# A change to a kernel

A Trainium2 kernel in raw Bass. Each change is traced through the code before it is run; then its result is given, and at the end why.

## The inputs

From the reference program:

~~~python
kernel_name = 'mk_adj_resnorm_d2_adj_64_5a3f1b'
~~~

The reference program's inputs, by name, type and shape:

~~~text
x: float32 [8, 3000, 64]
adj: float32 [8, 3000, 3000]
L0_gnn_kernel: float32 [4, 64, 16]
L0_gnn_attention_kernel: float32 [4, 64, 16]
L0_gnn_attention_kernel_2: float32 [4, 64, 16]
L0_gnn_bias: float32 [1, 1, 4, 16]
L1_gnn_Wm0: float32 [64, 64]
L1_gnn_Ws0: float32 [64, 64]
L1_gnn_b0: float32 [64]
L1_gnn_Wm1: float32 [64, 64]
L1_gnn_Ws1: float32 [64, 64]
L1_gnn_b1: float32 [64]
L1_gnn_Wm2: float32 [64, 64]
L1_gnn_Ws2: float32 [64, 64]
L1_gnn_b2: float32 [64]
~~~

## The kernel

This version passes the check below. Parts that the changes do not touch are left out, as marked.

~~~python
from contextlib import ExitStack
import concourse.bass as bass
from concourse import mybir
F32 = mybir.dt.float32
BF16 = mybir.dt.bfloat16
FP8 = mybir.dt.float8e4
U8 = mybir.dt.uint8
ALU = mybir.AluOpType
ACT = mybir.ActivationFunctionType
AX = mybir.AxisListType
B, N, F = 8, 3000, 64
H, D = 4, 16
HD = H * D
P = 125
T = N // P
CT = 4
C = CT * P
NC = N // C
PIECE = 2 * C
NJ = N // PIECE
BPP = PIECE // P
LAYERS = 3
PAIRS = H // 2
KS = 6 * D
KX = KS + 2
V = D + 1
# ... lines 27 to 47 stand in the diff
        def sb(name, shape, dt):
            return ctx.enter_context(nc.sbuf_tensor(name, shape, dt))
        def psum(name, shape, dt):
            return ctx.enter_context(nc.psum_tensor(name, shape, dt))
        def sem(name):
            return ctx.enter_context(nc.semaphore(name))
        AT = sb("AT", [P, T, N], U8)
        MT = sb("MT", [P, 2, T, C], BF16)
        FO = sb("FO", [KX, H, N], BF16)
        FS = sb("FS", [KS, 3, H, C], BF16)
        FQ = sb("FQ", [KX, 2, H, C], BF16)
        A32 = sb("A32", [P, 2, PIECE], F32)
        M16 = sb("M16", [P, 3, PIECE], BF16)
        E = sb("E", [128, 4, PIECE], F32)
        VA = sb("VA", [P, T, H, V], F32)
        OT = sb("OT", [128, C], F32)
        ON = sb("ON", [P, CT, H, V], F32)
# ... lines 65 to 71 stand in the diff
        shift = sb("shift", [P, H, 2], BF16)
        den = sb("den", [P, CT, H], F32)
        rden = sb("rden", [P, CT, H], F32)
        wqk = sb("wqk", [F, 2 * HD], F32)
        wv = sb("wv", [F, HD], F32)
        biasb = sb("biasb", [P, HD], F32)
        HT = sb("HT", [F + 1, N], F32)
        W3 = sb("W3", [F + 1, LAYERS, 2 * F], F32)
        floor = sb("floor", [P, LAYERS], F32)
        mean = sb("mean", [P, T], F32)
        var = sb("var", [P, T], F32)
        std = sb("std", [P, T], F32)
        rstd = sb("rstd", [P, T], F32)
        work = MT[:, :, :, :].rearrange("p a t c -> p (a t c)").bitcast(F32)
        TF = T * F
        X = work[:, 0:TF].rearrange("p (t f) -> p t f", f=F)
        HC = work[:, TF:2 * TF].rearrange("p (t f) -> p t f", f=F)
        SELF = work[:, 2 * TF:3 * TF].rearrange("p (t f) -> p t f", f=F)
        TMP = work[:, 3 * TF:4 * TF].rearrange("p (t f) -> p t f", f=F)
        M3 = work[:, 4 * TF:4 * TF + T * 3 * F // 2].bitcast(BF16).rearrange("p (t c) -> p t c", c=3 * F)
        assert 4 * TF + T * 3 * F // 2 <= T * C
        free = E[:, :, :].rearrange("p s c -> p (s c)")
        xin = free[0:P, 0:2 * CT * F].rearrange("p (s t f) -> p s t f", s=2, f=F)
        at = 2 * CT * F
        xT = free[0:F, at:at + 2 * C].rearrange("p (s c) -> p s c", s=2)
        at += 2 * C
        rest = free[:, at:at + C]
        at += C
        parts = free[:, at:at + 3 * C].bitcast(BF16).rearrange("p (s a c) -> p s a c", s=2, a=3)
        assert at + 3 * C <= 4 * PIECE and 2 * HD == 128
        pA = psum("pA", [128, 2, 512], F32)
        pB = psum("pB", [128, 2, 2, 512], F32)
        pO = psum("pO", [128, 512], F32)
# ... lines 105 to 110 stand in the diff
        w_turned = sem("w_turned")
        w_placed = sem("w_placed")
        x_in = [sem("x_in0"), sem("x_in1")]
        x_turned = sem("x_turned")
        x_sb = sem("x_sb")
        proj_full = sem("proj_full")
        val_full = sem("val_full")
        high_done = sem("high_done")
        val_done = sem("val_done")
        rest_done = sem("rest_done")
        mid_done = sem("mid_done")
        parts_done = sem("parts_done")
        scr_out = [sem("scr_out0"), sem("scr_out1")]
        fo_in = sem("fo_in")
        fs_in = sem("fs_in")
        a_in = [sem("a_in0"), sem("a_in1")]
        m16_ready = sem("m16_ready")
        fq_ready = sem("fq_ready")
        sn_full = sem("sn_full")
# ... lines 130 to 137 stand in the diff
        sx_full = sem("sx_full")
        exp_done = sem("exp_done")
        pv_done = sem("pv_done")
        ot_done = sem("ot_done")
        fin = sem("fin")
        x_res = sem("x_res")
        ln = sem("ln")
        std_done = sem("std_done")
        x1_done = sem("x1_done")
# ... lines 147 to 155 left out
        add_done = sem("add_done")
        y_done = sem("y_done")
        y_out = sem("y_out")
        passed = sem("passed")
        x_v = x.rearrange("b (t p) f -> b p t f", p=P)
        out_v = out.rearrange("b (t p) f -> b p t f", p=P)
        adj_v = adj.rearrange("b (t p) (j c) -> b t j p c", p=P, c=PIECE)
        scr_v = scratch.rearrange("a p n -> p a n")
        id_p = ident[0:P, 0:P]
# ... lines 165 to 177 stand in the diff
        @block.sync
        def _(sp):
            for dst, src in ((wqk[:, 0:HD], att1), (wqk[:, HD:2 * HD], att2), (wv[:, :], kernel)):
                sp.dma_start(dst.rearrange("f (h d) -> f h d", h=H), src.rearrange("h f d -> f h d")
                             ).then_inc(w_loaded, 16)
            sp.dma_start(biasb[:, :], bias.rearrange("a b h d -> (a b h d)").partition_broadcast(P)
                         ).then_inc(w_loaded, 16)
            for l in range(LAYERS):
                sp.dma_start(SELF[0:F, l, :], ws[l]).then_inc(w_loaded, 16)
                sp.dma_start(TMP[0:F, l, :], wm[l]).then_inc(w_loaded, 16)
            sp.wait_ge(consts, N_CONST)
            for l in range(LAYERS):
# ... lines 190 to 196 stand in the diff
            def load_queries(k, slot):
                for g in range(6):
                    sp.dma_start(FS[D * g:D * g + D, slot, :, :],
                                 scratch[PART_S[g], 0:HD, bass.ds(k * C, C)].rearrange(
# ... lines 201 to 209 stand in the diff
                apart(sp)
# ... lines 211 to 217 stand in the diff
                    if c + 2 < NC:
                        load_x(b, c + 2)
                for s in scr_out:
                    sp.wait_ge(s, (b + 1) * (16 * NC // 2))
                apart(sp)
                for g in range(6):
                    sp.dma_start(FO[D * g:D * g + D, :, :],
                                 scratch[PART_O[g], HD:2 * HD, :].rearrange("(h d) n -> d h n", h=H)
                                 ).then_inc(fo_in, 16)
# ... lines 227 to 234 stand in the diff
                apart(sp)
                sp.wait_ge(at_done, (b + 1) * T)
                apart(sp)
                sp.dma_start(X, x_v[b]).then_inc(x_res, 16)
                sp.wait_ge(y_done, b + 2)
                apart(sp)
                sp.dma_start(out_v[b], HC).then_inc(y_out, 16)
                sp.wait_ge(y_out, (b + 1) * 16)
                apart(sp)
        @block.tensor
        def _(pe):
            mm = nc.tensor.matmul
            pe.wait_ge(ident_step, 3)
            pe.wait_ge(w_loaded, 16 * (4 + 3 * LAYERS))
            for l in range(LAYERS):
                for o, w in ((0, SELF), (F, TMP)):
                    last = nc.tensor.transpose(pA[0:F, 0, 2 * F * l + o:2 * F * l + o + F], w[0:F, l, :],
                                               ident[0:F, 0:F])
            last.then_inc(w_turned, 1)
            pe.wait_ge(w_placed, 1)
            def prologue(b):
                for c in range(NC + 1):
# ... lines 257 to 263 stand in the diff
                                                       id_p)
# ... lines 265 to 274 stand in the diff
                            last = mm(pB[0:P, 1, d % 2, F * t:F * t + F], xT[:, d % 2, P * t:P * t + P],
                                      wv[:, :], start=True, stop=True)
                        last.then_inc(val_full, 1)
# ... lines 278 to 353 stand in the diff
                for g in range(NC + 1):
                    if g < NC:
                        if g >= 2:
                            pe.wait_ge(ht_done, n * NC + g - 1)
                        apart(pe)
                        for t in range(CT):
                            last = nc.tensor.transpose(pA[0:F, g % 2, P * t:P * t + P], HC[:, CT * g + t, :],
                                                       id_p)
                        last.then_inc(ht_full, 1)
                    if g >= 1:
                        d = g - 1
                        pe.wait_ge(ht_done, n * NC + d + 1)
                        if d >= 2:
                            pe.wait_ge(m3_done, n * NC + d - 1)
                            pe.wait_ge(self_done, n * NC + d - 1)
                        for t in range(CT):
                            q = C * d + P * t
                            last = mm(wx[d % 2][0:P, 2 * F * t:2 * F * t + 2 * F], HT[:, q:q + P],
                                      W3[:, l, :], start=True, stop=True)
                        last.then_inc(wx_full, 1)
                pe.wait_ge(m3_done, (n + 1) * NC)
                apart(pe)
                for t in range(T):
                    if t % 2 == 0 and t >= 8:
                        pe.wait_ge(acc_done, n * (T // 2) + t // 2 - 3)
                        apart(pe)
                    for i in range(T):
                        last = mm(pAcc[0:P, t // 2 % 4, 3 * F * (t % 2):3 * F * (t % 2) + 3 * F],
                                  AT[:, i, P * t:P * t + P].bitcast(FP8), M3[:, i, :],
                                  start=(i == 0), stop=(i == T - 1))
                    if t % 2:
# ... lines 385 to 395 stand in the diff
        def _(dve):
            v = nc.vector
# ... lines 398 to 403 stand in the diff
            v.memset(floor[:, LAYERS - 1:LAYERS], NEG).then_inc(consts, 1)
# ... lines 405 to 416 stand in the diff
                    v.tensor_tensor(rest, pB[:, 0, c % 2, 0:C], parts[:, c % 2, 0, :], ALU.subtract
                                    ).then_inc(rest_done, 1)
                    dve.wait_ge(rest_done, n)
                    v.tensor_copy(parts[:, c % 2, 1, :], rest).then_inc(mid_done, 1)
                    dve.wait_ge(mid_done, n)
                    v.tensor_tensor(parts[:, c % 2, 2, :], rest, parts[:, c % 2, 1, :], ALU.subtract
                                    ).then_inc(parts_done, 1)
# ... lines 424 to 483 stand in the diff
                v.tensor_tensor(X, X, first_in, ALU.add).then_inc(ln, 1)
                dve.wait_ge(ln, n + 1)
                v.tensor_reduce(mean[:, :], X, AX.X, ALU.add).then_inc(ln, 1)
                dve.wait_ge(ln, n + 2)
                v.tensor_scalar(mean[:, :], mean[:, :], 1.0 / F, None, ALU.mult).then_inc(ln, 1)
                dve.wait_ge(ln, n + 3)
                v.tensor_tensor(X, X, bc(mean), ALU.subtract).then_inc(ln, 1)
                dve.wait_ge(ln, n + 4)
                v.tensor_tensor(TMP, X, X, ALU.mult).then_inc(ln, 1)
                dve.wait_ge(ln, n + 5)
                v.tensor_reduce(var[:, :], TMP, AX.X, ALU.add).then_inc(ln, 1)
                dve.wait_ge(ln, n + 6)
                v.tensor_scalar(var[:, :], var[:, :], 1.0 / F, EPS, ALU.mult, ALU.add).then_inc(ln, 1)
                dve.wait_ge(std_done, m)
                v.reciprocal(rstd[:, :], std[:, :]).then_inc(ln, 1)
                dve.wait_ge(ln, n + 8)
                v.tensor_tensor(dst, X, bc(rstd), ALU.mult).then_inc(done, 1)
            def layer(b, l):
                n = b * LAYERS + l
                for g in range(NC):
                    q = slice(CT * g, CT * g + CT)
                    wxm = wx[g % 2][0:P, :].rearrange("p (t c) -> p t c", t=CT)[:, :, F:2 * F]
                    dve.wait_ge(self_done, n * NC + g + 1)
                    if g >= 1:
                        dve.wait_ge(m3_done, n * NC + g)
                    v.tensor_tensor(TMP[:, q, :], wxm, M3[:, q, 0:F], ALU.subtract).then_inc(m3_step, 1)
                    dve.wait_ge(m3_step, (n * NC + g) * 2 + 1)
                    v.tensor_copy(M3[:, q, F:2 * F], TMP[:, q, :]).then_inc(m3_step, 1)
                    dve.wait_ge(m3_step, (n * NC + g) * 2 + 2)
                    v.tensor_tensor(M3[:, q, 2 * F:3 * F], TMP[:, q, :], M3[:, q, F:2 * F], ALU.subtract
                                    ).then_inc(m3_done, 1)
                for q in range(T // 2):
                    m = n * (T // 2) + q + 1
                    dve.wait_ge(acc_full, m)
                    v.tensor_reduce(TMP[:, 2 * q:2 * q + 2, :],
                                    pAcc[0:P, q % 4, 0:6 * F].rearrange("p (t a f) -> p t f a", t=2, a=3),
                                    AX.X, ALU.add).then_inc(acc_done, 1)
                    dve.wait_ge(acc_done, m)
                    v.tensor_tensor(HC[:, 2 * q:2 * q + 2, :], TMP[:, 2 * q:2 * q + 2, :],
# ... lines 523 to 535 stand in the diff
                with dve.Fori(0, LAYERS) as l:
                    layer(b, l)
                dve.wait_ge(x1_done, b + 1)
                dve.wait_ge(hc_ready, (b + 1) * (LAYERS + 1))
                layernorm(b * 16 + 8, b * 2 + 2, HC, HC, y_done)
        @block.scalar
        def _(act):
            cp = nc.scalar.copy
            act.wait_ge(consts, N_CONST)
            act.wait_ge(w_turned, 1)
            cp(W3[0:F, :, :], pA[0:F, 0, 0:2 * F * LAYERS].rearrange("p (l c) -> p l c", l=LAYERS)
               ).then_inc(w_placed, 1)
# ... lines 548 to 603 stand in the diff
                    if g < NC:
                        act.wait_ge(ht_full, n * NC + g + 1)
                        cp(HT[0:F, C * g:C * g + C], pA[0:F, g % 2, 0:C]).then_inc(ht_done, 1)
                    if g >= 1:
                        d = g - 1
                        q = slice(CT * d, CT * d + CT)
                        w = wx[d % 2][0:P, :].rearrange("p (t c) -> p t c", t=CT)
                        act.wait_ge(wx_full, n * NC + d + 1)
                        cp(M3[:, q, 0:F], w[:, :, F:2 * F])
# ... lines 613 to 622 stand in the diff
                with act.Fori(0, LAYERS) as l:
                    layer(b, l)
                root(b * 16 + 8, 1)
        @block.gpsimd
        def _(pool):
            g = nc.gpsimd
            g.memset(ident[:, :], 0.0).then_inc(ident_step, 1)
            pool.wait_ge(ident_step, 1)
            g.affine_select(out=ident[:, :], in_=ident[:, :], compare_op=ALU.not_equal, fill=1.0, base=0,
                            pattern=[[-1, 128]], channel_multiplier=1).then_inc(ident_step, 1)
# ... lines 633 to 666 stand in the diff
_INS = ["x", "adj", "L0_gnn_kernel", "L0_gnn_attention_kernel", "L0_gnn_attention_kernel_2", "L0_gnn_bias",
        "L1_gnn_Wm0", "L1_gnn_Ws0", "L1_gnn_b0", "L1_gnn_Wm1", "L1_gnn_Ws1", "L1_gnn_b1",
        "L1_gnn_Wm2", "L1_gnn_Ws2", "L1_gnn_b2"]
def kernel(**inputs):
    import concourse.bacc as bacc
    import numpy as np
    from concourse.bass_utils import run_bass_kernel_spmd
    nc = bacc.Bacc("TRN2", target_bir_lowering=False, num_devices=1, dynamic_dma_scratch_size=1024)
    arrays, args = {}, {}
    for name in _INS:
        a = np.ascontiguousarray(inputs[name])
        arrays[f"in_{name}"] = a
        args[name] = nc.dram_tensor(f"in_{name}", a.shape, mybir.dt.from_np(a.dtype), kind="ExternalInput").ap()
    out = nc.dram_tensor("out_0", (B, N, F), F32, kind="ExternalOutput").ap()
# ... lines 681 to 686 left out
~~~

## The check

Each version is built for the chip and then run in the instruction-level simulator with its race detector on. The run must end, and the outputs must be finite and agree with the reference within bounds. A version can fail by a data race, a semaphore race, a deadlock, NaN or inf, wrong values, a read of memory that it has not written, or a refusal by the build. The simulator fills memory that was never written with NaN and refuses most reads of bytes that still belong to an earlier tile.

## Change 1, to the kernel above

~~~diff
--- before.py
+++ after.py
@@ -27,21 +27,43 @@
 UNITS = CT * NJ * H
 assert UNITS == T * PAIRS
 PIECES = CT * NJ
-LAG = 3
+LAG = 5
 BIG = 2.0 ** 35
 ONE8 = 56.0
 EPS = 1e-5
 NEG = -3.0e38
 PART_S = (0, 0, 1, 1, 0, 2)
 PART_O = (0, 1, 0, 1, 2, 0)
-def region_plan():
-    plan = [(4 * p + 1, "mask", p) for p in range(PIECES)]
-    plan += [(12 * t + 14, "shift", t) for t in range(CT)]
+def turn_plan():
+    plan = [(4 * p + 1, "mask", p, 0) for p in range(PIECES)]
+    for t in range(CT):
+        step = (t + 1) * NJ * H + 4
+        plan.append((step % UNITS, "shift", t, step // UNITS))
+    plan.append((LAG + 5, "result", 0, 2))
     return sorted(plan)
-PLAN = region_plan()
-MISC_A, MISC_B = len(PLAN), 1
-MISC_GRAPH = NC * (MISC_A + MISC_B)
-TURN_OF = {(kind, i): n for n, (_, kind, i) in enumerate(PLAN)}
+PLAN = turn_plan()
+assert PLAN[-1][1:] == ("mask", PIECES - 1, 0)
+def back(k, n):
+    return k - n if isinstance(k, int) else (k[0], k[1] - n)
+def exists(k):
+    return not isinstance(k, int) or 0 <= k < NC
+def slot(k, n):
+    return k % n if isinstance(k, int) else (k[0] + k[1] % n) % n
+def upto(b, k, per, i):
+    if isinstance(k, int):
+        return b * (NC * per) + (k * per + i)
+    return (b * NC + k[0]) * per + (k[1] * per + i)
+def upto_b(b, k, per, i):
+    if isinstance(k, int):
+        return (b * NC + k) * per + i
+    return (b * NC + k[0]) * per + (k[1] * per + i)
+def first_tile(k):
+    return k * CT if isinstance(k, int) else k[0] * CT + k[1] * CT
+def plan_of(k):
+    return [t for t in PLAN if exists(back(k, t[3]))]
+def unit_b(k, x):
+    c, u = (back(k, 1), x) if x >= 0 else (back(k, 2), x + UNITS)
+    return (c, u) if exists(c) else (None, -1)
 def build(nc, x, adj, kernel, att1, att2, bias, wm, ws, bb, out):
     scratch = nc.dram_tensor("scratch", (3, 2 * HD, N), BF16, kind="Internal").ap()
     with ExitStack() as ctx:
@@ -65,7 +87,7 @@
         H0 = sb("H0", [P, T, HD], F32)
         ident = sb("ident", [128, 128], F32)
         ident16 = sb("ident16", [128, 128], BF16)
-        cm = sb("cm", [P, H, NJ], F32)
+        cm = sb("cm", [P, 2, H, NJ], F32)
         mx = sb("mx", [P, H], F32)
         sh = sb("sh", [P, H], F32)
         sh2 = sb("sh2", [P, H], F32)
@@ -105,6 +127,7 @@
         misc = psum("misc", [128, 512], F32)
         misc16 = misc[:, :].bitcast(BF16).rearrange("p (b c) -> p b c", c=128)
         pAcc = pB[:, :, :, :].rearrange("p a b c -> p (a b) c")
+        wx = (pB[:, 0, 0, :], pB[:, 0, 1, :])
         w_loaded = sem("w_loaded")
         consts = sem("consts")
         ident_step = sem("ident_step")
@@ -130,8 +153,8 @@
         max_done = sem("max_done")
         stat = sem("stat")
         shift_done = sem("shift_done")
-        misc_full = sem("misc_full")
-        misc_done = sem("misc_done")
+        turned = {"mask": sem("mask_turned"), "shift": sem("shift_turned"), "result": sem("result_turned")}
+        placed = {"mask": sem("mask_placed"), "shift": sem("shift_placed"), "result": sem("result_placed")}
         at_done = sem("at_done")
         sm_full = sem("sm_full")
         relu_done = sem("relu_done")
@@ -165,13 +188,17 @@
         id16 = ident16[0:P, 0:P]
         def banks(ap):
             return ap.rearrange("p (a c) -> p a c", a=2)
-        def chunks(b, k):
-            return b * NC + k
-        def turns(b, k):
-            if isinstance(k, int) and k == 0:
-                return b * MISC_GRAPH
-            return b * MISC_GRAPH + k * (MISC_A + MISC_B) - MISC_B
-        N_CONST = 7
+        def bank_a(k, u):
+            alone = isinstance(k, int) and k == 0
+            return (pA[:, :, :], pB[:, 0, :, :], pB[:, 1, :, :])[u % 3 if alone else 0]
+        def last_chunk(k):
+            return isinstance(k, int) and k == NC - 1
+        def bank_b(k, u):
+            return (pB[:, 0, :, :], pB[:, 1, :, :], pA[:, :, :])[u % 3 if last_chunk(k) else u % 2]
+        PER_CHUNK = {"mask": PIECES, "shift": CT, "result": 1}
+        def nth(b, k, kind, i):
+            return upto(b, k, PER_CHUNK[kind], i + 1)
+        N_CONST = 8
         def apart(eng):
             eng.sem_inc(passed, 1)
         block = ctx.enter_context(nc.Block())
@@ -190,7 +217,7 @@
                 sp.dma_start(W3[F:F + 1, l, 0:F], bb[l].unsqueeze(0)).then_inc(w_loaded, 16)
             def load_x(b, c):
                 if c >= 2:
-                    sp.wait_ge(x_turned, chunks(b, c) - 1)
+                    sp.wait_ge(x_turned, upto(b, c, 1, -1))
                     apart(sp)
                 sp.dma_start(xin[:, c % 2, :, :], x_v[b, :, CT * c:CT * c + CT, :]
                              ).then_inc(x_in[c % 2], 16)
@@ -201,9 +228,9 @@
                                      "(h d) n -> d h n", h=H)).then_inc(fs_in, 16)
             def load_rows(b, k):
                 for p in range(PIECES):
-                    sp.wait_ge(m16_ready, chunks(b, k) * PIECES + p + 1)
+                    sp.wait_ge(m16_ready, upto(b, k, PIECES, p + 1))
                     apart(sp)
-                    sp.dma_start(A32[:, p % 2, :], adj_v[b, k * CT + p // NJ, p % NJ]
+                    sp.dma_start(A32[:, p % 2, :], adj_v[b, first_tile(k) + p // NJ, p % NJ]
                                  ).then_inc(a_in[p % 2], 16)
             with sp.Fori(0, B) as b:
                 sp.wait_ge(y_done, b + 1)
@@ -211,7 +238,7 @@
                 load_x(b, 0)
                 load_x(b, 1)
                 for c in range(NC):
-                    sp.wait_ge(parts_done, chunks(b, c) + 1)
+                    sp.wait_ge(parts_done, upto(b, c, 1, 1))
                     apart(sp)
                     sp.dma_start(scr_v[:, :, C * c:C * c + C], parts[:, c % 2, :, :]
                                  ).then_inc(scr_out[c % 2], 16)
@@ -227,8 +254,12 @@
                 load_queries(0, 0)
                 load_rows(b, 0)
                 load_queries(1, 1)
-                with sp.Fori(1, NC - 1) as k:
-                    load_rows(b, k)
+                load_rows(b, 1)
+                load_queries(2, 2)
+                with sp.Fori(2, NC - 1) as k:
+                    load_rows(b, (k, 0))
+                    sp.wait_ge(sm_full, upto(b, (k, -1), UNITS, 0))
+                    apart(sp)
                     load_queries(k + 1, (k + 1) % 3)
                 load_rows(b, NC - 1)
                 sp.wait_ge(relu_done, (b + 1) * (NC * UNITS))
@@ -257,7 +288,7 @@
                     if c < NC:
                         pe.wait_ge(x_in[c % 2], (b * (NC // 2) + c // 2 + 1) * 16)
                         if c >= 2:
-                            pe.wait_ge(x_sb, chunks(b, c) - 1)
+                            pe.wait_ge(x_sb, upto(b, c, 1, -1))
                         apart(pe)
                         for t in range(CT):
                             last = nc.tensor.transpose(pA[0:F, c % 2, P * t:P * t + P], xin[:, c % 2, t, :],
@@ -265,10 +296,10 @@
                         last.then_inc(x_turned, 1)
                     if c >= 1:
                         d = c - 1
-                        pe.wait_ge(x_sb, chunks(b, d) + 1)
+                        pe.wait_ge(x_sb, upto(b, d, 1, 1))
                         if d >= 2:
-                            pe.wait_ge(rest_done, chunks(b, d) - 1)
-                            pe.wait_ge(val_done, chunks(b, d) - 1)
+                            pe.wait_ge(rest_done, upto(b, d, 1, -1))
+                            pe.wait_ge(val_done, upto(b, d, 1, -1))
                         mm(pB[:, 0, d % 2, 0:C], wqk[:, :], xT[:, d % 2, :], start=True, stop=True
                            ).then_inc(proj_full, 1)
                         for t in range(CT):
@@ -278,76 +309,90 @@
             def scores_a(b, k, u):
                 t, j, h = u // (NJ * H), u // H % NJ, u % H
                 if u == 0:
-                    pe.wait_ge(fs_in, (chunks(b, k) + 1) * 96)
-                pe.wait_ge(max_done, chunks(b, k) * UNITS + u + 1)
+                    pe.wait_ge(fs_in, upto(b, k, 96, 96))
+                if not (isinstance(k, int) and k == 0):
+                    pe.wait_ge(max_done, upto(b, k, UNITS, u + 1))
+                elif u >= 3:
+                    pe.wait_ge(max_done, upto(b, k, UNITS, u - 1))
                 for a in range(2):
-                    last = mm(pA[0:P, a, 0:C], FS[:, k % 3, h, P * t:P * t + P],
+                    last = mm(bank_a(k, u)[0:P, a, 0:C], FS[:, slot(k, 3), h, P * t:P * t + P],
                               FO[0:KS, h, PIECE * j + C * a:PIECE * j + C * a + C], start=True, stop=True)
                 last.then_inc(sn_full, 1)
-            def turn(b, k, kind, i):
-                n = turns(b, k) + TURN_OF[kind, i]
-                pe.wait_ge(misc_done, n + 1)
+            def turn(b, k, n):
+                plan = plan_of(k)
+                _, kind, i, ago = plan[n]
+                if n > 0:
+                    _, before, j, c = plan[n - 1]
+                    pe.wait_ge(placed[before], nth(b, back(k, c), before, j))
+                elif not (isinstance(k, int) and k == 0):
+                    _, before, j, c = plan_of(back(k, 1))[-1]
+                    pe.wait_ge(placed[before], nth(b, back(k, 1 + c), before, j))
                 if kind == "mask":
-                    pe.wait_ge(m16_ready, chunks(b, k) * PIECES + i + 3)
+                    pe.wait_ge(m16_ready, upto(b, k, PIECES, i + 3))
                     for s in range(BPP):
                         last = nc.tensor.transpose(misc16[0:P, s, 0:P], M16[:, i % 3, P * s:P * s + P], id16)
-                else:
-                    pe.wait_ge(shift_done, chunks(b, k) * CT + i + 1)
+                elif kind == "shift":
+                    pe.wait_ge(shift_done, nth(b, back(k, ago), "shift", i))
                     for h in range(H):
                         last = nc.tensor.transpose(misc16[KS:KX, h, 0:P], shift[:, h, :], id16)
-                last.then_inc(misc_full, 1)
+                else:
+                    pe.wait_ge(ot_done, nth(b, back(k, ago), "result", i))
+                    apart(pe)
+                    for t in range(CT):
+                        last = nc.tensor.transpose(misc[0:P, 128 * t:128 * t + 128], OT[:, P * t:P * t + P],
+                                                   ident[:, :])
+                last.then_inc(turned[kind], 1)
             def scores_b(b, k, u):
                 i, pair = u // PAIRS, u % PAIRS
-                pe.wait_ge(exp_done, chunks(b, k) * UNITS + u + 1)
+                if not last_chunk(k) or u < 2:
+                    pe.wait_ge(exp_done, upto_b(b, k, UNITS, u + 1))
+                elif u == 2:
+                    pe.wait_ge(max_done, upto(b, NC, UNITS, 1))
+                else:
+                    pe.wait_ge(exp_done, upto_b(b, k, UNITS, u))
                 for a in range(2):
                     h = 2 * pair + a
-                    last = mm(pB[0:P, u % 2, a, 0:C], FO[0:KS, h, P * i:P * i + P], FS[:, k % 3, h, :],
+                    last = mm(bank_b(k, u)[0:P, a, 0:C], FO[0:KS, h, P * i:P * i + P], FS[:, slot(k, 3), h, :],
                               start=True, stop=True)
                 last.then_inc(sm_full, 1)
             def exponent_b(b, k, u):
                 i, pair = u // PAIRS, u % PAIRS
                 if u == 0:
-                    pe.wait_ge(fq_ready, chunks(b, k) + 1)
-                    pe.wait_ge(misc_done, turns(b, k + 1) + 1)
-                pe.wait_ge(relu_done, chunks(b, k) * UNITS + u + 1)
+                    pe.wait_ge(fq_ready, upto(b, k, 1, 1))
+                    pe.wait_ge(placed["shift"], nth(b, k, "shift", CT - 1))
+                pe.wait_ge(relu_done, upto_b(b, k, UNITS, u + 1))
                 for a in range(2):
                     h = 2 * pair + a
-                    last = mm(pB[0:P, u % 2, a, 0:C], FO[0:KX, h, P * i:P * i + P], FQ[:, k % 2, h, :],
+                    last = mm(bank_b(k, u)[0:P, a, 0:C], FO[0:KX, h, P * i:P * i + P], FQ[:, slot(k, 2), h, :],
                               start=False, stop=True, skip_group_check=True)
                 last.then_inc(sx_full, 1)
             def values_b(b, k, i):
-                pe.wait_ge(exp_done, chunks(b, k) * UNITS + 2 * i + 4)
+                pe.wait_ge(exp_done, upto_b(b, k, UNITS, 2 * i + 4))
+                if i == 0 and not (isinstance(k, int) and k == 0):
+                    pe.wait_ge(ot_done, upto(b, k, 1, 0))
                 for h in range(H):
                     last = mm(pO[32 * h:32 * h + V, 0:C], VA[:, i, h, :],
                               E[0:P, (2 * i + h // 2) % 4, C * (h % 2):C * (h % 2) + C],
                               start=(i == 0), stop=(i == T - 1))
                 last.then_inc(pv_done, 1)
-            def region(b, k, a, bb_):
-                lag = LAG if a and bb_ else 0
-                plan = list(PLAN) if a else []
-                for s in range(UNITS + (4 if bb_ else 0)):
-                    if bb_ and s < UNITS:
-                        scores_b(b, k - 1, s)
-                    if a and 0 <= s - lag < UNITS:
-                        scores_a(b, k, s - lag)
-                    if bb_ and 1 <= s <= UNITS:
-                        exponent_b(b, k - 1, s - 1)
-                    if bb_ and s >= 4 and s % 2 == 0:
-                        values_b(b, k - 1, (s - 4) // 2)
-                    while plan and plan[0][0] == s - lag:
-                        turn(b, k, *plan.pop(0)[1:])
-                for _, kind, i in plan:
-                    turn(b, k, kind, i)
-                if bb_:
-                    pe.wait_ge(ot_done, (chunks(b, k - 1) + 1) * H)
-                    n = turns(b, k) + (MISC_A if a else 0)
-                    pe.wait_ge(misc_done, n + 1)
-                    apart(pe)
-                    for t in range(CT):
-                        last = nc.tensor.transpose(misc[0:P, 128 * t:128 * t + 128], OT[:, P * t:P * t + P],
-                                                   ident[:, :])
-                    last.then_inc(misc_full, 1)
-            wx = (pO, misc)
+            def body(b, k, steps=UNITS):
+                plan = plan_of(k)
+                n = 0
+                for r in range(steps):
+                    c, u = unit_b(k, r - LAG - 2)
+                    if c is not None:
+                        exponent_b(b, c, u)
+                    c, u = unit_b(k, r - LAG - 5)
+                    if c is not None and u % 2 == 0:
+                        values_b(b, c, u // 2)
+                    if exists(k) and r < UNITS:
+                        scores_a(b, k, r)
+                    while n < len(plan) and plan[n][0] == r:
+                        turn(b, k, n)
+                        n += 1
+                    c, u = unit_b(k, r - LAG)
+                    if c is not None:
+                        scores_b(b, c, u)
             def layer(b, l):
                 n = b * LAYERS + l
                 pe.wait_ge(hc_ready, b * (LAYERS + 1) + l + 1)
@@ -385,11 +430,15 @@
                         last.then_inc(acc_full, 1)
             with pe.Fori(0, B) as b:
                 prologue(b)
+                pe.wait_ge(rest_done, upto(b, NC, 1, 0))
+                pe.wait_ge(val_done, upto(b, NC, 1, 0))
                 pe.wait_ge(fo_in, (b + 1) * 96)
-                region(b, 0, True, False)
-                with pe.Fori(1, NC) as k:
-                    region(b, k, True, True)
-                region(b, NC, False, True)
+                body(b, 0)
+                body(b, 1)
+                with pe.Fori(2, NC) as k:
+                    body(b, (k, 0))
+                body(b, NC)
+                body(b, NC + 1, LAG + 6)
                 with pe.Fori(0, LAYERS) as l:
                     layer(b, l)
         @block.vector
@@ -398,6 +447,7 @@
             v.memset(FO[KS:KX, :, :], 1.0).then_inc(consts, 1)
             v.memset(VA[:, :, :, :], 1.0).then_inc(consts, 1)
             v.memset(OT[:, :], 0.0).then_inc(consts, 1)
+            v.memset(pO[:, :], 0.0).then_inc(consts, 1)
             v.memset(W3[:, :, :], 0.0).then_inc(consts, 1)
             v.memset(HT[F:F + 1, :], 1.0).then_inc(consts, 1)
             v.memset(floor[:, 0:LAYERS - 1], 0.0).then_inc(consts, 1)
@@ -405,12 +455,11 @@
             dve.sem_inc(max_done, 1)
             dve.sem_inc(y_done, 1)
             dve.sem_inc(exp_done, 2)
-            dve.sem_inc(misc_done, 1)
             dve.sem_inc(m16_ready, 2)
             dve.wait_ge(consts, N_CONST)
             def prologue(b):
                 for c in range(NC):
-                    n = chunks(b, c) + 1
+                    n = upto(b, c, 1, 1)
                     dve.wait_ge(high_done, n)
                     if c >= 1:
                         dve.wait_ge(parts_done, n - 1)
@@ -424,60 +473,73 @@
             def maximum_a(b, k, u):
                 p, h = u // H, u % H
                 if h == 0:
-                    dve.wait_ge(m16_ready, chunks(b, k) * PIECES + p + 3)
-                dve.wait_ge(sn_full, chunks(b, k) * UNITS + u + 1)
+                    dve.wait_ge(m16_ready, upto(b, k, PIECES, p + 3))
+                dve.wait_ge(sn_full, upto(b, k, UNITS, u + 1))
                 apart(dve)
-                v.tensor_tensor_reduce(pA[0:P, :, 0:C], pA[0:P, :, 0:C], banks(M16[:, p % 3, :]), 1.0, NEG,
-                                       ALU.add, ALU.max, cm[:, h, p % NJ:p % NJ + 1]).then_inc(max_done, 1)
-            def shifts_a(b, k, t):
-                n = (chunks(b, k) * CT + t) * 4
-                dve.wait_ge(max_done, chunks(b, k) * UNITS + (t + 1) * NJ * H + 1)
-                v.tensor_reduce(mx[:, :], cm[:, :, :], AX.X, ALU.max).then_inc(stat, 1)
-                dve.wait_ge(stat, n + 1)
-                v.tensor_scalar(sh2[:, :], mx[:, :], -1.25, None, ALU.mult).then_inc(stat, 1)
-                dve.wait_ge(stat, n + 2)
-                v.scalar_tensor_tensor(out=sh[:, :], in0=mx[:, :], scalar=-0.25, op0=ALU.mult,
-                                       in1=sh2[:, :], op1=ALU.min).then_inc(stat, 1)
-                dve.wait_ge(stat, n + 3)
-                v.tensor_copy(shift[:, :, 0], sh[:, :]).then_inc(stat, 1)
-                dve.wait_ge(stat, n + 4)
-                v.tensor_tensor(shift[:, :, 1], sh[:, :], shift[:, :, 0], ALU.subtract
-                                ).then_inc(shift_done, 1)
+                pu = bank_a(k, u)[0:P, :, 0:C]
+                v.tensor_tensor_reduce(pu, pu, banks(M16[:, p % 3, :]), 1.0, NEG,
+                                       ALU.add, ALU.max, cm[:, p // NJ % 2, h, p % NJ:p % NJ + 1]).then_inc(max_done, 1)
+            def shift_step(b, k, t, i):
+                n = nth(b, k, "shift", t) * 4 - 4
+                if i == 0:
+                    dve.wait_ge(max_done, upto(b, k, UNITS, (t + 1) * NJ * H + 1))
+                    v.tensor_reduce(mx[:, :], cm[:, t % 2, :, :], AX.X, ALU.max).then_inc(stat, 1)
+                else:
+                    dve.wait_ge(stat, n + i)
+                if i == 1:
+                    v.tensor_scalar(sh2[:, :], mx[:, :], -1.25, None, ALU.mult).then_inc(stat, 1)
+                if i == 2:
+                    v.scalar_tensor_tensor(out=sh[:, :], in0=mx[:, :], scalar=-0.25, op0=ALU.mult,
+                                           in1=sh2[:, :], op1=ALU.min).then_inc(stat, 1)
+                if i == 3:
+                    v.tensor_copy(shift[:, :, 0], sh[:, :]).then_inc(stat, 1)
+                if i == 4:
+                    v.tensor_tensor(shift[:, :, 1], sh[:, :], shift[:, :, 0], ALU.subtract
+                                    ).then_inc(shift_done, 1)
             def relu_b(b, k, u):
                 if u == 0:
-                    dve.wait_ge(misc_done, turns(b, k + 1) + 1)
-                dve.wait_ge(sm_full, chunks(b, k) * UNITS + u + 1)
+                    dve.wait_ge(placed["mask"], nth(b, k, "mask", PIECES - 1))
+                dve.wait_ge(sm_full, upto(b, k, UNITS, u + 1))
                 i = u // PAIRS
-                v.scalar_tensor_tensor(out=pB[0:P, u % 2, :, 0:C], in0=pB[0:P, u % 2, :, 0:C], scalar=0.0,
-                                       op0=ALU.max, in1=MT[:, k % 2, i, :].unsqueeze(1).broadcast_to([P, 2, C]),
+                pu = bank_b(k, u)[0:P, :, 0:C]
+                v.scalar_tensor_tensor(out=pu, in0=pu, scalar=0.0, op0=ALU.max,
+                                       in1=MT[:, slot(k, 2), i, :].unsqueeze(1).broadcast_to([P, 2, C]),
                                        op1=ALU.add).then_inc(relu_done, 1)
-            def finish_b(b, k, n):
-                f = chunks(b, k) * 5
-                h0 = H0[:, bass.ds(k * CT, CT), :]
+            def finish_step(b, k, i):
+                h0 = H0[:, bass.ds(first_tile(k), CT), :]
                 h04 = h0.rearrange("p t (h d) -> p t h d", h=H)
-                dve.wait_ge(misc_done, n + 2)
-                v.tensor_scalar(den[:, :, :], ON[:, :, :, D], 1e-30, None, ALU.max).then_inc(fin, 1)
-                dve.wait_ge(fin, f + 1)
-                v.reciprocal(rden[:, :, :], den[:, :, :]).then_inc(fin, 1)
-                dve.wait_ge(fin, f + 2)
-                v.tensor_tensor(h04, ON[:, :, :, 0:D], rden[:, :, :].unsqueeze(3).broadcast_to([P, CT, H, D]),
-                                ALU.mult).then_inc(fin, 1)
-                dve.wait_ge(fin, f + 3)
-                v.tensor_tensor(h0, h0, biasb[:, :].unsqueeze(1).broadcast_to([P, CT, HD]), ALU.add
-                                ).then_inc(fin, 1)
-                dve.wait_ge(fin, f + 4)
-                v.tensor_scalar(h0, h0, 0.0, None, ALU.max).then_inc(fin, 1)
-            def region(b, k, a, bb_):
-                lag = LAG if a and bb_ else 0
-                for s in range(UNITS + lag):
-                    if a and 0 <= s - lag < UNITS:
-                        maximum_a(b, k, s - lag)
-                        if (s - lag + 1) % (NJ * H) == 0:
-                            shifts_a(b, k, (s - lag) // (NJ * H))
-                    if bb_ and s < UNITS:
-                        relu_b(b, k - 1, s)
-                if bb_:
-                    finish_b(b, k - 1, turns(b, k) + (MISC_A if a else 0))
+                if i == 0:
+                    dve.wait_ge(placed["result"], nth(b, k, "result", 0))
+                    v.tensor_scalar(den[:, :, :], ON[:, :, :, D], 1e-30, None, ALU.max).then_inc(fin, 1)
+                else:
+                    dve.wait_ge(fin, upto(b, k, 5, i))
+                if i == 1:
+                    v.reciprocal(rden[:, :, :], den[:, :, :]).then_inc(fin, 1)
+                if i == 2:
+                    v.tensor_tensor(h04, ON[:, :, :, 0:D],
+                                    rden[:, :, :].unsqueeze(3).broadcast_to([P, CT, H, D]),
+                                    ALU.mult).then_inc(fin, 1)
+                if i == 3:
+                    v.tensor_tensor(h0, h0, biasb[:, :].unsqueeze(1).broadcast_to([P, CT, HD]), ALU.add
+                                    ).then_inc(fin, 1)
+                if i == 4:
+                    v.tensor_scalar(h0, h0, 0.0, None, ALU.max).then_inc(fin, 1)
+            def body(b, k, steps=UNITS):
+                for r in range(steps):
+                    since, t = (r + 1) % (NJ * H), (r + 1) // (NJ * H) - 1
+                    c = k if t >= 0 else back(k, 1)
+                    small = [2 * since - 1, 2 * since] if since <= 2 and exists(c) else []
+                    if exists(k) and r < UNITS:
+                        maximum_a(b, k, r)
+                    if small and small[0] >= 1 and r < UNITS:
+                        shift_step(b, c, t % CT, small[0])
+                    c2, u = unit_b(k, r - LAG)
+                    if c2 is not None:
+                        relu_b(b, c2, u)
+                    if small and r < UNITS:
+                        shift_step(b, c, t % CT, small[1])
+                    if 0 <= r - LAG - 6 < 5 and exists(back(k, 2)):
+                        finish_step(b, back(k, 2), r - LAG - 6)
             def layernorm(n, m, first_in, dst, done):
                 def bc(s):
                     return s[:, :].unsqueeze(2).broadcast_to([P, T, F])
@@ -523,13 +585,14 @@
                                     SELF[:, 2 * q:2 * q + 2, :], ALU.add).then_inc(add_done, 1)
                 dve.wait_ge(add_done, (n + 1) * (T // 2))
                 v.tensor_scalar(HC, HC, floor[:, bass.ds(l, 1)], None, ALU.max).then_inc(hc_ready, 1)
-            wx = (pO, misc)
             with dve.Fori(0, B) as b:
                 prologue(b)
-                region(b, 0, True, False)
-                with dve.Fori(1, NC) as k:
-                    region(b, k, True, True)
-                region(b, NC, False, True)
+                body(b, 0)
+                body(b, 1)
+                with dve.Fori(2, NC) as k:
+                    body(b, (k, 0))
+                body(b, NC)
+                body(b, NC + 1, LAG + 11)
                 dve.wait_ge(x_res, (b + 1) * 16)
                 dve.wait_ge(fin, (b + 1) * (5 * NC))
                 layernorm(b * 16, b * 2 + 1, H0[:, :, :], HC, hc_ready)
@@ -548,56 +611,55 @@
             def prologue(b):
                 for c in range(NC + 1):
                     if c < NC:
-                        act.wait_ge(x_turned, chunks(b, c) + 1)
+                        act.wait_ge(x_turned, upto(b, c, 1, 1))
                         if c >= 2:
-                            act.wait_ge(val_full, chunks(b, c) - 1)
+                            act.wait_ge(val_full, upto(b, c, 1, -1))
                         cp(xT[:, c % 2, :], pA[0:F, c % 2, 0:C]).then_inc(x_sb, 1)
                     if c >= 1:
                         d = c - 1
-                        act.wait_ge(proj_full, chunks(b, d) + 1)
+                        act.wait_ge(proj_full, upto(b, d, 1, 1))
                         if d >= 2:
                             act.wait_ge(scr_out[d % 2], (b * (NC // 2) + d // 2) * 16)
                         cp(parts[:, d % 2, 0, :], pB[:, 0, d % 2, 0:C]).then_inc(high_done, 1)
-                        act.wait_ge(val_full, chunks(b, d) + 1)
+                        act.wait_ge(val_full, upto(b, d, 1, 1))
                         cp(VA[:, CT * d:CT * d + CT, :, 0:D],
                            pB[0:P, 1, d % 2, 0:CT * F].rearrange("p (t h d) -> p t h d", t=CT, h=H)
                            ).then_inc(val_done, 1)
-            def empty(b, k, kind, i):
-                act.wait_ge(misc_full, turns(b, k) + TURN_OF[kind, i] + 1)
+            def empty(b, k, n):
+                _, kind, i, ago = plan_of(k)[n]
+                c = back(k, ago)
+                act.wait_ge(turned[kind], nth(b, c, kind, i))
                 if kind == "mask":
                     t, j = i // NJ, i % NJ
-                    cp(MT[:, k % 2, BPP * j:BPP * j + BPP, P * t:P * t + P], misc16[0:P, :, 0:P]
-                       ).then_inc(misc_done, 1)
+                    cp(MT[:, slot(c, 2), BPP * j:BPP * j + BPP, P * t:P * t + P], misc16[0:P, :, 0:P]
+                       ).then_inc(placed[kind], 1)
+                elif kind == "shift":
+                    cp(FQ[KS:KX, slot(c, 2), :, P * i:P * i + P], misc16[KS:KX, 0:H, 0:P]).then_inc(placed[kind], 1)
                 else:
-                    cp(FQ[KS:KX, k % 2, :, P * i:P * i + P], misc16[KS:KX, 0:H, 0:P]).then_inc(misc_done, 1)
+                    cp(ON[:, :, :, :], misc[0:P, :].rearrange("p (t h v) -> p t h v", t=CT, h=H)[:, :, :, 0:V]
+                       ).then_inc(placed[kind], 1)
             def exp_b(b, k, u):
-                act.wait_ge(sx_full, chunks(b, k) * UNITS + u + 1)
-                if u >= 4:
-                    act.wait_ge(pv_done, chunks(b, k) * T + u // 2 - 1)
-                nc.scalar.activation(banks(E[0:P, u % 4, :]), pB[0:P, u % 2, :, 0:C], ACT.Exp, scale=0.2
+                act.wait_ge(sx_full, upto(b, k, UNITS, u + 1))
+                if u >= 4 or not (isinstance(k, int) and k == 0):
+                    act.wait_ge(pv_done, upto(b, k, T, u // 2 - 1))
+                nc.scalar.activation(banks(E[0:P, u % 4, :]), bank_b(k, u)[0:P, :, 0:C], ACT.Exp, scale=0.2
                                      ).then_inc(exp_done, 1)
-            def region(b, k, a, bb_):
-                lag = LAG if a and bb_ else 0
-                plan = list(PLAN) if a else []
-                for s in range(UNITS + (4 if bb_ else 0)):
-                    if bb_ and 1 <= s <= UNITS:
-                        exp_b(b, k - 1, s - 1)
-                    while plan and plan[0][0] == s - lag:
-                        empty(b, k, *plan.pop(0)[1:])
-                if bb_:
-                    act.wait_ge(pv_done, (chunks(b, k - 1) + 1) * T)
-                    for h in range(H):
-                        cp(OT[32 * h:32 * h + V, :], pO[32 * h:32 * h + V, 0:C]).then_inc(ot_done, 1)
-                for _, kind, i in plan:
-                    empty(b, k, kind, i)
-                if bb_:
-                    act.wait_ge(misc_full, turns(b, k) + (MISC_A if a else 0) + 1)
-                    cp(ON[:, :, :, :], misc[0:P, :].rearrange("p (t h v) -> p t h v", t=CT, h=H)[:, :, :, 0:V]
-                       ).then_inc(misc_done, 1)
+            def body(b, k, steps=UNITS):
+                plan = plan_of(k)
+                n = 0
+                for r in range(steps):
+                    c, u = unit_b(k, r - LAG - 1)
+                    if c is not None:
+                        exp_b(b, c, u)
+                    if r == LAG + 4 and exists(back(k, 2)):
+                        act.wait_ge(pv_done, upto(b, back(k, 1), T, 0))
+                        cp(OT[:, :], pO[:, 0:C]).then_inc(ot_done, 1)
+                    while n < len(plan) and plan[n][0] <= r:
+                        empty(b, k, n)
+                        n += 1
             def root(n, m):
                 act.wait_ge(ln, n + 7)
                 nc.scalar.activation(std[:, :], var[:, :], ACT.Sqrt).then_inc(std_done, 1)
-            wx = (pO, misc)
             def layer(b, l):
                 n = b * LAYERS + l
                 for g in range(NC + 1):
@@ -613,10 +675,12 @@
                         cp(SELF[:, q, :], w[:, :, 0:F]).then_inc(self_done, 1)
             with act.Fori(0, B) as b:
                 prologue(b)
-                region(b, 0, True, False)
-                with act.Fori(1, NC) as k:
-                    region(b, k, True, True)
-                region(b, NC, False, True)
+                body(b, 0)
+                body(b, 1)
+                with act.Fori(2, NC) as k:
+                    body(b, (k, 0))
+                body(b, NC)
+                body(b, NC + 1, LAG + 6)
                 root(b * 16, 0)
                 act.wait_ge(hc_ready, b * (LAYERS + 1) + 1)
                 cp(X, HC).then_inc(x1_done, 1)
@@ -633,34 +697,35 @@
             pool.wait_ge(ident_step, 2)
             g.tensor_copy(ident16[:, :], ident[:, :]).then_inc(ident_step, 1)
             def quarter(b, k):
-                pool.wait_ge(fs_in, (chunks(b, k) + 1) * 96)
+                pool.wait_ge(fs_in, upto(b, k, 96, 96))
                 if k >= 2:
-                    pool.wait_ge(sx_full, chunks(b, k - 1) * UNITS)
+                    pool.wait_ge(sx_full, upto(b, back(k, 1), UNITS, 0))
                 apart(pool)
-                g.tensor_scalar(FQ[0:KS, k % 2, :, :], FS[:, k % 3, :, :], 0.25, 1.0, ALU.mult, ALU.mult
+                g.tensor_scalar(FQ[0:KS, slot(k, 2), :, :], FS[:, slot(k, 3), :, :], 0.25, 1.0, ALU.mult, ALU.mult
                                 ).then_inc(fq_ready, 1)
             def mask(b, k, p):
-                pool.wait_ge(a_in[p % 2], (chunks(b, k) * (PIECES // 2) + p // 2 + 1) * 16)
+                pool.wait_ge(a_in[p % 2], upto(b, k, 8 * PIECES, (p // 2 + 1) * 16))
                 if p >= 3:
-                    pool.wait_ge(max_done, chunks(b, k) * UNITS + (p - 2) * H + 1)
-                    pool.wait_ge(misc_full, turns(b, k) + TURN_OF["mask", p - 3] + 1)
+                    pool.wait_ge(max_done, upto(b, k, UNITS, (p - 2) * H + 1))
+                    pool.wait_ge(turned["mask"], nth(b, k, "mask", p - 3))
                 elif k >= 1:
-                    pool.wait_ge(max_done, chunks(b, k - 1) * UNITS + (p - 2 + PIECES) * H + 1)
-                    pool.wait_ge(misc_full, turns(b, k - 1) + TURN_OF["mask", p - 3 + PIECES] + 1)
+                    pool.wait_ge(max_done, upto(b, back(k, 1), UNITS, (p - 2 + PIECES) * H + 1))
+                    pool.wait_ge(turned["mask"], nth(b, k, "mask", p - 3))
                 apart(pool)
                 g.tensor_scalar(M16[:, p % 3, :], A32[:, p % 2, :], -1.0, BIG, ALU.add, ALU.mult
                                 ).then_inc(m16_ready, 1)
             def adjacency8(b, k, t):
-                pool.wait_ge(misc_done, turns(b, k) + TURN_OF["mask", NJ * t + NJ - 1] + 2)
+                pool.wait_ge(placed["mask"], nth(b, k, "mask", NJ * t + NJ - 1))
                 q = C * k + P * t
                 apart(pool)
-                g.tensor_scalar(AT[:, :, q:q + P], MT[:, k % 2, :, P * t:P * t + P], ONE8 / BIG, ONE8,
+                g.tensor_scalar(AT[:, :, q:q + P], MT[:, slot(k, 2), :, P * t:P * t + P], ONE8 / BIG, ONE8,
                                 ALU.mult, ALU.add).then_inc(at_done, 1)
             with pool.Fori(0, B) as b:
                 for k in range(NC):
-                    quarter(b, k)
                     for p in range(PIECES):
                         mask(b, k, p)
+                        if p == 4:
+                            quarter(b, k)
                         if p % NJ == NJ - 1 and p >= 2 * NJ - 1:
                             adjacency8(b, k, p // NJ - 1)
                     adjacency8(b, k, CT - 1)
~~~

### Trace

1. Hunks in order.
- Header: LAG 3 to 5, new `turn_plan`, helpers `back`, `slot`, `upto`, `unit_b`.
- Buffers: `cm` gets two slots. `wx` moves from (`pO`, `misc`) to `pB` banks 0 and 1.
- Semaphores: `misc_full`/`misc_done` become `turned`/`placed`, one of each per kind. `N_CONST` goes to 8.
- Banks: `bank_a` uses three bank pairs in chunk 0, `bank_b` three in chunk 5.
- SP: query loads stay behind the rows, and in the loop get a `sm_full` wait.
- PE, DVE, ACT: `region` becomes `body`, in which B work crosses the body boundary. `shifts_a` and `finish_b` are split into steps. `pO` gets a memset and one OT copy covers 128 partitions.
- Pool: `quarter` moves after mask 4 and waits by kind.

2. Constants: NC=6, T=24, NJ=3, UNITS=48, PIECES=12. Masks fall at 1, 5, ..., 45 and shifts 0, 1, 2 at 16, 28, 40. Shift 3 has step 52, so r=4 with ago 1, and result is at 10 with ago 2. The last entry is (45, mask, 11, 0), so the assertion holds. Bodies are 0, 1, (2..5, 0), 6 and a short 7.

3. Are all B units covered? `scores_b` uses x=r-5. Body 1 does units 0..42 of chunk 0, and body 2 does 43..47 at r=0..4. `exponent_b` (r-7) leaves 41..47 for r=0..6. `values_b` (r-10) ends with u=46 at r=8. In body 7 PE and ACT run 11 steps, reaching the OT copy at r=9 and the result at r=10. DVE runs 16 steps, reaching finish steps at r=11..15. Covered.

4. Do tuple chunks count the same? For (k,-1), `upto` gives (6b+k)*per-per+i, which is chunk k-1. `slot((k,-1),3)` is (k+2)%3. Chunk 0 as the back-1 chunk occurs only as an int in body 1, and chunk 5 as an int in bodies 6 and 7, so both special bank rules see ints where needed. `a_in`: 8*12=96 per chunk equals 6 DMAs of 16. Agreed.

5. A banks. In chunk 0, unit u>=3 waits `max_done` >= u-1. With the initial 1 that means units 0..u-3 are finished, the last user of that pair. Units 0..2 follow PE waits on all `rest_done` and `val_done`, and the `x_sb` wait for the last chunk, so prologue readers of pB and pA are finished. Body 1 u=0 waits 48+1, meaning all 48 maxima, which also frees pB before `scores_b` at r=5.

6. B banks. Normally `exp_done` >= base+u+1 with an initial 2 frees unit u-2. Chunk 4 ends with unit 46 on pB0 and 47 on pB1. Chunk 5 u=0 needs 46 and u=1 needs 47: the counts give exactly those. u=2 takes pA and waits 288(b+1)+1, all maxima. u=3 waits base+3, so unit 0 is finished. No two engines meet in a bank.

7. Do PE and ACT deadlock at r=9, 10? ACT step 9: exp(3), OT copy, mask 2. exp(3) needs PE exponent(3), first in PE step 10. The copy needs all previous `pv_done`, issued at PE r=8. PE then runs values(0), which waits `ot_done` for earlier chunks, and turn result, which waits `placed["mask"]` for mask 2. Both come from ACT step 9. ACT step 10: exp(4) needs exponent(4) at PE step 11, where relu(4) is from DVE step 9, and `pv_done` for i=0 from PE step 10. No cycle. At r=4, exp(46) needs PE exponent at r=5, which precedes the turn at 5 that waits for shift 3. Closed.

8. The misc chain. Within a batch, each turn waits for the preceding placement. Body 6 keeps shift 3 and result. Its first waits for mask 11 of chunk 5. Body 7's first takes body 6's last, `c=2`, hence chunk 4: result count 6b+5. Correct, and misc has no other user now.

9. DVE shifts. r=11 runs step 0, r=12 steps 1 and 2, r=13 steps 3 and 4. The fourth starts at r=47 and continues at r=0, 1 of the next body, including body 6. `stat` takes four counts per shift, matching `nth*4-4`. While mx is read, new maxima write the other `cm` slot. Could `shift` be overwritten before PE transposes it? Shift t=1 writes at r=25, after `sn_full` for unit 25, while PE turned t=0 at r=16. The Trainium skill's TensorE page states matmuls complete in program order, so that closes it. PE turn shift 3 at r=4 follows DVE r=1.

10. MT and FQ. Mask 0 of chunk k+2 is placed at r=1, while relu of chunk k runs until r=4 on the same slot. Is that a race? Mask 0 writes tiles 0..7, while units 44..47 read tiles 22 and 23. Mask 1 (tiles 8..15) is at r=5. Mask 2 (16..23) is at r=9, after PE exponent 47 at r=6 waited for `relu_done`. Disjoint or ordered. FQ: chunk k shift 0 lands at r=16, after exponent 47 of k-2 at r=6. `quarter(k)` waits `sx_full` through k-2.

11. FS and `fs_in`. Loading k+1 replaces k-2, and SP waits `sm_full` through k-2. The quarter of k-2 is covered because exponent u=0 waited `fq_ready`. Can DMAs of two loads meet one `fs_in` wait? Load k+1 follows `load_rows(k)`, whose last piece needs mask (k,9), and Pool passes `quarter(k)` after mask 4. So the previous 96 have been waited for. For k=0, load 1 is likewise behind mask 9. Closed.

12. Pool progress. Mask 4 needs max of mask 1, DVE r=7. PE at r=7 needs `fq_ready` of k-1 and shift 3 placed at r=4. `quarter(k)` needs PE r=6. Mask 5 is first needed at r=20. `adjacency8(k,3)` needs ACT r=45, before any need for the next mask 0. Early masks with p<3 wait on mask p-3 of k-1 by right counts. No cycle.

13. E, pO and ON. exp u=0, 1 wait for all but the last value group of the prior chunk, and u=2, 3 for all. Slots match. For pO, memset fills all 128 partitions. Values write 17 per quadrant, and `start=True` clears bits, not data, as the Trainium skill's PSUM page says, so rows 17..31 stay zero and the 128-partition copy is finite. `wx` no longer touches pO. ON is written at ACT r=10 and read at DVE r=11..13 after `placed["result"]`. `fin` totals 30 per batch.

14. `wx` on pB against `pAcc`. PE starts `pAcc` after all `m3_done`. DVE's `m3_done` follows its `self_done` wait, so both readers of wx have finished. The next layer waits `hc_ready`, after every `add_done`. `exp_done` for the last units was waited for in `values_b`. Ordered.

15. Build. `consts` has eight increments: FO, VA, OT, pO, W3, HT and two for floor. PSUM stays at 8 banks. SBUF sum: AT 72000, MT 48000, FO 24000, FS 12000, FQ 8000, A32 8000, M16 6000, E 16000, VA 6528, OT 2000, ON 1088, H0 6144, HT 12000, W3 1536 and about 2480 of small ones, near 225776. The limit is about 228,200, and the growth is 48 bytes. The PSUM memset is F32 on VectorE, legal.

16. No fault found. The riskiest access is the early MT placement under a running relu, closed by the disjoint tiles and the `relu_done` wait ahead of mask 2. The forecast is a pass. What doubt remains lies in the many rewritten counts.

Verdict before the run: it passes the check (chance of passing: 87 in 100).

### Result

The version passed the check.

## Why change 1 passed

A near version failed with a data race:

~~~text
RaceCondition: Single-core race (core 0)
WRITE(cm) without proper synchronization with prior op READ(cm) which is DVE instruction #51, but this WRITE is only synchronized with DVE instructions through #50.
Prior Instruction I-4782 : DVE TensorReduce wait:S[max_done]>=R[DVE_tmp_4779] out=[dt.float32@mx_set:[[4, 125], [1, 4]]] in=[dt.float32@cm_set:[[12, 125], [3, 4], [1, 3]]] op=AluOpType.max axis=AxisListType.X  update:S[stat]++1
[cut]
~~~

From that version to this one (the hunks that bear on the fault; 5 others are left out):

~~~diff
--- before.py
+++ after.py
@@ -88,5 +88,5 @@
         ident = sb("ident", [128, 128], F32)
         ident16 = sb("ident16", [128, 128], BF16)
-        cm = sb("cm", [P, H, NJ], F32)
+        cm = sb("cm", [P, 2, H, NJ], F32)
         mx = sb("mx", [P, H], F32)
         sh = sb("sh", [P, H], F32)
@@ -478,10 +479,10 @@
                 pu = bank_a(k, u)[0:P, :, 0:C]
                 v.tensor_tensor_reduce(pu, pu, banks(M16[:, p % 3, :]), 1.0, NEG,
-                                       ALU.add, ALU.max, cm[:, h, p % NJ:p % NJ + 1]).then_inc(max_done, 1)
+                                       ALU.add, ALU.max, cm[:, p // NJ % 2, h, p % NJ:p % NJ + 1]).then_inc(max_done, 1)
             def shift_step(b, k, t, i):
                 n = nth(b, k, "shift", t) * 4 - 4
                 if i == 0:
                     dve.wait_ge(max_done, upto(b, k, UNITS, (t + 1) * NJ * H + 1))
-                    v.tensor_reduce(mx[:, :], cm[:, :, :], AX.X, ALU.max).then_inc(stat, 1)
+                    v.tensor_reduce(mx[:, :], cm[:, t % 2, :, :], AX.X, ALU.max).then_inc(stat, 1)
                 else:
                     dve.wait_ge(stat, n + i)
~~~

The tightest place is `cm`. DVE issues step 0 of a shift, `v.tensor_reduce(mx[:, :], cm[:, t % 2, :, :], ...)`, at r=11. At r=12 `maximum_a` comes first. Only after it does `shift_step` reach `dve.wait_ge(stat, n + i)`, the wait that covers the reduce. Unit 12 starts a new row tile, with `p // NJ % 2` equal to 1, so it writes slot 1 while the reduce reads slot 0. Slot 0 is written again at unit 24, long after the `stat` wait at r=12. The tile that ends at r=47 uses slot 1, which is next written at r=12 of the following body, after the `stat` wait at r=0.

The near version had one slot, `cm[:, h, p % NJ:p % NJ + 1]`, and reduced `cm[:, :, :]`. Its message names the TensorReduce as the earlier reader, DVE #51, and says the write is synchronized only through #50. The writer is not printed; it is likely the maximum right after the reduce. The code and the message give the rule: the checker wants a waited-for increment or an explicit drain between a compute engine's read and a later overwrite, even by the same engine. Whether the single slot gives bad values on a chip was not run. The Trainium skill warns of same-engine read-after-write on VectorE.

The trace in hindsight. The forecast was right. Step 9 decided it with "new maxima write the other `cm` slot", but never followed the return to the first slot. Its "While mx is read" names the wrong buffer for this hazard: step 0 reads `cm` and writes `mx`. The pass settles the doubt about the rewritten counts in the simulator.

To carry over. When a reduction chain is split so that other work on the same engine runs between its steps, check whether the next writer of the reduced buffer is issued before the wait that covers the read, and follow a second slot until it is written again.
